# A change to a kernel

A Trainium2 kernel in raw Bass. Each change is traced through the code before it is run; then its result is given, and at the end why.

## The inputs

From the reference program:

~~~python
kernel_name = 'mk_macaron_d2_jaxref_r8_98ced8'
~~~

The reference program's inputs, by name, type and shape:

~~~text
L0_attn_x: float32 [2, 1024, 128]
L0_attn_W_attn: float32 [128, 384]
L0_attn_b_attn: float32 [384]
L0_attn_W_proj: float32 [128, 128]
L0_attn_b_proj: float32 [128]
L0_ffn_gate_w: float32 [8, 128]
L0_ffn_gate_bias: float32 [8]
L0_ffn_w1: float32 [8, 256, 128]
L0_ffn_w2: float32 [8, 128, 256]
L0_ffn_w3: float32 [8, 256, 128]
L0_ffn_sw1: float32 [256, 128]
L0_ffn_sw2: float32 [128, 256]
L0_ffn_sw3: float32 [256, 128]
L1_attn_Wq: float32 [128, 128]
L1_attn_bq: float32 [128]
L1_attn_Wk: float32 [128, 128]
L1_attn_bk: float32 [128]
L1_attn_Wv: float32 [128, 128]
L1_attn_bv: float32 [128]
L1_attn_Wo: float32 [128, 128]
L1_attn_bo: float32 [128]
L1_attn_rel_bias: float32 [32, 16]
L1_attn_W1: float32 [128, 128]
L1_attn_b1: float32 [128]
L1_attn_W2: float32 [128, 128]
L1_attn_b2: float32 [128]
L1_ffn_attn_norm_w: float32 [128]
L1_ffn_ffn_norm_w: float32 [128]
L1_ffn_qkv_w: float32 [128, 1536]
L1_ffn_qkv_b: float32 [1536]
L1_ffn_proj_w: float32 [1024, 128]
L1_ffn_proj_b: float32 [128]
L1_ffn_attn_sink: float32 [16]
L1_ffn_gate_w: float32 [128, 32]
L1_ffn_gate_b: float32 [32]
L1_ffn_W_up: float32 [32, 128, 256]
L1_ffn_W_down: float32 [32, 128, 128]
~~~

## The kernel

This version passes the check below. Parts that the changes do not touch are left out, as marked.

~~~python
import numpy as np
import concourse.bass as bass
from concourse import mybir
from contextlib import ExitStack
F32 = mybir.dt.float32
F32R = mybir.dt.float32r
BF16 = mybir.dt.bfloat16
U32 = mybir.dt.uint32
ACT = mybir.ActivationFunctionType
ALU = mybir.AluOpType
AX = mybir.AxisListType.X
D = 128
B, L = 2, 1024
T = B * L
NC = 512
NCH = T // NC
NT = T // 128
EPS = 1e-5
MASKED = -1e30
def chunk(n, width=NC):
    return slice(n * width, (n + 1) * width)
class Phase:
    cleared = []
    def __init__(self, nc, tag):
        self.nc, self.tag = nc, tag
# ... lines 26 to 36 left out
    def sb(self, name, shape, dt=F32):
        return self.stack.enter_context(self.nc.sbuf_tensor(f"{self.tag}_{name}", shape, dt))
    def ps(self, name, shape=(128, NC), dt=F32):
        return self.stack.enter_context(self.nc.psum_tensor(f"{self.tag}_{name}", list(shape), dt))
    def sem(self, name):
        self.semaphores.append(self.nc.alloc_semaphore(f"{self.tag}_{name}"))
        return self.semaphores[-1]
    def block(self):
        return self.stack.enter_context(self.nc.Block())
class Early:
    def __init__(self, phase, dram, *names):
        self.dram, self.names = dram, names
        self.loaded = phase.sem("early_loaded")
        self.sbuf = {name: phase.sb(name, list(dram[name].shape)) for name in names}
    def load(self, sp):
        for name in self.names:
            sp.dma_start(self.sbuf[name][:], self.dram[name]).then_inc(self.loaded, 16)
# ... lines 54 to 73 left out
def feature_norm(nc, tag, sbuf, src, dst, eps, center=True, weight=None, second=None,
                 early=None):
    with Phase(nc, tag) as p:
# ... lines 77 to 103 left out
        def lay(engine, n, columns, into, done):
            engine.tensor_tensor(
# ... lines 106 to 108 left out
                ALU.mult).then_inc(done[n % 2], 1)
# ... lines 110 to 162 left out
        def _(act):
# ... lines 164 to 167 left out
            def deviations(n):
                act.wait_ge(power_done, n + 1)
                act.activation(dev[:, chunk(n, per_chunk)], power[n % 2][:], ACT.Sqrt,
                               bias=eps_col[:, 0:1], scale=1.0 / D ** 2).then_inc(dev_done, 1)
# ... lines 172 to 188 left out
        def _(dve):
            def centre(n):
                if center:
                    dve.wait_ge(mean_done, n + 1)
                    dve.tensor_tensor(dst[:, chunk(n)], src[:, chunk(n)], mean[n % 2][:],
                                      ALU.subtract).then_inc(centered, 1)
            def inverse(n):
                dve.wait_ge(dev_done, n + 1)
                dve.reciprocal(inv[:, chunk(n, per_chunk)], dev[:, chunk(n, per_chunk)]).then_inc(inv_done, 1)
# ... lines 198 to 202 left out
            def scale(n):
                if second is not None:
                    dve.wait_ge(spread2_done, n + 1)
                    dve.scalar_tensor_tensor(out=second[0][:, chunk(n)], in0=x[:, chunk(n)],
                                             scalar=second[1], in1=spread2[n][:], op0=ALU.mult,
                                             op1=ALU.mult).then_inc(scaled2, 1)
                    dve.wait_ge(scaled2, n + 1)
                dve.wait_ge(spread_done, n + 1)
                if weight is None:
                    dve.tensor_tensor(dst[:, chunk(n)], x[:, chunk(n)], spread[n][:],
                                      ALU.mult).then_inc(scaled, 1)
                else:
                    dve.scalar_tensor_tensor(out=dst[:, chunk(n)], in0=x[:, chunk(n)],
                                             scalar=weight, in1=spread[n][:],
                                             op0=ALU.mult, op1=ALU.mult).then_inc(scaled, 1)
# ... lines 218 to 229 left out
            if second is not None:
                dve.wait_ge(inv_done, NCH)
                dve.wait_ge(column, NCH)
                dve.tensor_tensor(inv2[:], inv[:], inv[:], ALU.mult).then_inc(column, 1)
                dve.wait_ge(column, NCH + 1)
                dve.tensor_tensor(inv2[:], inv2[:], power_sb[:], ALU.mult).then_inc(column, 1)
                dve.wait_ge(dev2_done, 1)
                dve.reciprocal(inv2[:], dev2[:]).then_inc(column, 1)
                dve.wait_ge(column, NCH + 3)
                dve.scalar_tensor_tensor(out=inv2[:], in0=inv2[:], scalar=1.0 / D, in1=inv[:],
                                         op0=ALU.mult, op1=ALU.mult).then_inc(inv2_done, 1)
                dve.wait_ge(inv2_done, 1)
                for n in range(0, NCH, 2):
                    lay(dve, n, inv2, diagonal2, diagonals2)
                scale(0)
# ... lines 245 to 251 stand in the diff
        three = [128, NT, E]
        biased, scores, hit = p.sb("biased", three), p.sb("scores", three), p.sb("hit", three)
        combine = p.sb("combine", three)
        col, total = p.sb("col", [128, NT]), p.sb("total", [128, NT])
        top, place = p.sb("top", [128, NT, 8]), p.sb("place", [128, NT, 8], U32)
        placef, picked = p.sb("placef", [128, NT, 8]), p.sb("picked", [128, NT, 8])
        combine_T, ones = p.sb("combine_T", [E, T]), p.sb("ones", [1, T])
# ... lines 259 to 265 stand in the diff
            return t.unsqueeze(2).to_broadcast([128, NT, E])
        def over_tiles(t):
            return t.unsqueeze(1).to_broadcast([128, NT, E])
        @block.tensor
        def _(pe):
            for t in range(NT):
                mm = pe.matmul(logits[:, t, :], h[:, chunk(t, 128)], gate[:, 0:E], start=True, stop=True)
            mm.then_inc(logits_done, 1)
            pe.wait_ge(combine_done, 1)
            for t in range(NT):
                mm = pe.transpose(turned[t // 4][0:E, chunk(t % 4, 128)], combine[:, t, :],
                                  sbuf["ident"][:])
                if t % 4 == 3:
                    mm.then_inc(turned_done, 1)
# ... lines 280 to 291 stand in the diff
        @block.vector
        def _(dve):
            count = [0]
            def done(instruction):
                count[0] += 1
                instruction.then_inc(vec, 1)
                dve.wait_ge(vec, count[0])
            dve.wait_ge(logits_done, 1)
            if softmax_first:
                done(dve.tensor_reduce(col[:], logits[:], AX, ALU.max))
                dve.tensor_tensor(biased[:], logits[:], over_experts(col[:]),
                                  ALU.subtract).then_inc(shifted, 1)
                dve.wait_ge(exp_done, 1)
                done(dve.tensor_reduce(total[:], scores[:], AX, ALU.add))
                done(dve.reciprocal(total[:], total[:]))
                done(dve.tensor_tensor(scores[:], scores[:], over_experts(total[:]), ALU.mult))
                done(dve.tensor_tensor(biased[:], scores[:], over_tiles(bias), ALU.add))
            else:
                done(dve.tensor_tensor(biased[:], logits[:], over_tiles(bias), ALU.add))
            for t in range(NT):
                count[0] += 1
                dve.max(top[:, t, :], biased[:, t, :]).then_inc(vec, 1)
            for t in range(NT):
                dve.wait_ge(vec, count[0])
                dve.max_index(place[:, t, :], top[:, t, :], biased[:, t, :]).then_inc(vec, 1)
# ... lines 317 to 363 stand in the diff
    CUT_AT, CUT_DOWN_AT = 0, 2
# ... lines 365 to 389 stand in the diff
        block = p.block()
        STEP_CREDIT, EXPERT_CREDIT = 2, 2 * steps
        total = routed + (1 if shared else 0)
        def place(j):
            return j // steps, (j % steps) // halves, j % halves
        def cut_hidden(engine, it, j):
            s = j % SLOTS
            engine.wait_ge(high_done, it * (2 * steps) + j + 1)
            engine.tensor_tensor(low[s][:], hidden[s][:], high[s][:], ALU.subtract
                                 ).then_inc(low_done[j % BY_POOL == BY_POOL - 1], 1)
        def pair_steps(engine, step):
            looped = pairs if shared else pairs - 1
            with engine.Fori(0, looped) as it:
                for j in range(2 * steps):
                    step(it, j, it * 2 + j // steps + 1)
            for j in range(steps if shared else 2 * steps):
                k = looped * 2 + j // steps + 1
# ... lines 407 to 455 stand in the diff
            pe.sem_inc(down_done, EXPERT_CREDIT)
            for n in range(NCH):
                pe.matmul(y[n][:], sbuf["zero_bf"][:, 0:128], sbuf["zero_bf"][:, :], start=True,
                          stop=False, skip_group_check=True)
            def up(it, j):
                slot, n, half = place(j % (2 * steps))
                if j % steps == 0:
                    pe.wait_ge(w_low_done, it * 2 + j // steps + 1 + 2)
                pe.wait_ge(product_done, it * (2 * steps) + j - 1 + STEP_CREDIT)
                for which in range(2):
                    at = slice(half * 256 + which * 128, half * 256 + which * 128 + 128)
                    for part, (a, b) in enumerate([(w_high, h_high), (w_high, h_low), (w_low, h_high)]):
                        mm = pe.matmul(gate_up[j % 2][:, which, :], a[slot][:, at], b[:, chunk(n)],
                                       start=(part == 0), stop=(part == 2))
                mm.then_inc(gate_up_done, 1)
            def down(it, j):
                slot, n, half = place(j)
                if j % steps == 0:
                    pe.wait_ge(down_low_done, it * 2 + slot + 1 + 2)
                if j % BY_POOL == BY_POOL - 1:
                    pe.wait_ge(low_done[1], it * (2 * steps // BY_POOL) + (j + 1) // BY_POOL)
                else:
                    pe.wait_ge(low_done[0], it * (2 * steps - 2 * steps // BY_POOL) + j + 1 - j // BY_POOL)
                for a, b in [(down_high, high), (down_low, high), (down_high, low)]:
                    mm = pe.matmul(y[n][:], a[slot][:, chunk(half, 128)], b[j % SLOTS][:], start=False,
# ... lines 481 to 484 left out
            left = steps if shared else 2 * steps
            def step(it, j, following):
                if not (isinstance(it, int) and j + LEAD >= left):
                    up(it, j + LEAD)
                down(it, j)
            pair_steps(pe, step)
        @block.scalar
        def _(act):
            def silu(it, j):
                act.wait_ge(gate_up_done, it * (2 * steps) + j + 1)
                act.activation(gated[j % SLOTS][:], gate_up[j % 2][:, 0, :], ACT.Silu
                               ).then_inc(silu_done, 1)
            def cut_weights(loaded, k, slot):
                act.wait_ge(w_loaded[slot], loaded * 16)
                act.activation(w_high[slot][:], w[slot][:], ACT.Copy).then_inc(w_high_done, 1)
            def cut_down(loaded, k, slot):
                act.wait_ge(down_loaded[slot], loaded * 16)
                act.wait_ge(down_done, k * steps - steps + EXPERT_CREDIT)
                act.activation(down_high[slot][:], w_down[slot][:], ACT.Copy).then_inc(down_high_done, 1)
            def step(it, j, following):
                if not (isinstance(it, int) and j + 1 == left):
                    silu(it, j + 1)
                act.wait_ge(hidden_done, it * (2 * steps) + j + 1 + EXPERT_CREDIT)
                act.activation(high[j % SLOTS][:], hidden[j % SLOTS][:], ACT.Copy).then_inc(high_done, 1)
                at = (it + 1 + j // steps, following, (j // steps + 1) % 2)
                if following is not None and j % steps == CUT_AT:
                    cut_weights(*at)
# ... lines 512 to 519 stand in the diff
        def _(dve):
            dve.sem_inc(product_done, STEP_CREDIT)
            dve.sem_inc(hidden_done, EXPERT_CREDIT)
            if inner is not None:
                dve.scalar_tensor_tensor(out=x[:], in0=inner[:], scalar=0.5, in1=x[:], op0=ALU.mult,
                                         op1=ALU.add).then_inc(inner_added, 1)
            def step(it, j, following):
                slot, n, half = place(j)
                s = j % SLOTS
                dve.wait_ge(silu_done, it * (2 * steps) + j + 1)
                dve.tensor_tensor(hidden[s][:], gate_up[j % 2][:, 1, :], gated[s][:],
                                  ALU.mult).then_inc(product_done, 1)
                if j % BY_POOL:
                    cut_hidden(dve, it, j - 1)
                if j % steps == 0:
                    dve.wait_ge(share_loaded[slot], it * 16 + 16)
                dve.wait_ge(product_done, it * (2 * steps) + j + 1 + STEP_CREDIT)
                dve.tensor_tensor(hidden[s][:], hidden[s][:], share[slot][:, chunk(n)],
                                  ALU.mult).then_inc(hidden_done, 1)
            pair_steps(dve, step)
            if inner is not None:
                dve.wait_ge(inner_added, 1)
            dve.wait_ge(down_done, total * steps + EXPERT_CREDIT)
            for n in range(NCH):
                dve.scalar_tensor_tensor(out=x[:, chunk(n)], in0=y[n][:], scalar=0.5,
                                         in1=x[:, chunk(n)], op0=ALU.mult,
                                         op1=ALU.add).then_inc(x_done, 1)
            dve.wait_ge(x_done, NCH)
HEADS, KV, DH = 16, 4, 64
REP = HEADS // KV
WINDOW = 128
def window_qkv(nc, tag, h, q, k, v, early):
    ROT, BLOCKS, W_SLOTS = 3, 10, 3
    V_AT = BLOCKS * 256
    with Phase(nc, tag) as p:
# ... lines 555 to 557 left out
        bias, v_bias = early["win_qk_b"], early["win_v_b"]
        w_high = [p.sb(f"w_high{s}", [128, 256], F32R) for s in range(W_SLOTS)]
        w_low = [p.sb(f"w_low{s}", [128, 256], F32R) for s in range(W_SLOTS)]
        h_high, h_low = p.sb("h_high", [128, T], F32R), p.sb("h_low", [128, T], F32R)
# ... lines 562 to 566 left out
        w_high_done, w_low_done = p.sem("w_high_done"), p.sem("w_low_done")
# ... lines 568 to 587 left out
        def _(pe):
# ... lines 589 to 595 left out
            for i, (m, n) in enumerate(items):
                if n == 0:
                    pe.wait_ge(w_low_done, m + 1)
# ... lines 599 to 606 left out
        def _(act):
            for n in range(NCH):
                act.activation(h_high[:, chunk(n)], h[:, chunk(n)], ACT.Copy).then_inc(h_high_done, 1)
            early.wait(act)
            for m in range(BLOCKS):
                if m >= W_SLOTS:
                    act.wait_ge(acc_done, (m - W_SLOTS + 1) * NCH)
                act.activation(w_high[m % W_SLOTS][:], w[:, chunk(m, 256)], ACT.Copy
                               ).then_inc(w_high_done, 1)
        @block.vector
        def _(dve):
            def cut(m):
                dve.wait_ge(w_high_done, m + 1)
                dve.tensor_tensor(w_low[m % W_SLOTS][:], w[:, chunk(m, 256)], w_high[m % W_SLOTS][:],
                                  ALU.subtract).then_inc(w_low_done, 1)
            for n in range(NCH):
                dve.wait_ge(h_high_done, n + 1)
                dve.tensor_tensor(h_low[:, chunk(n)], h[:, chunk(n)], h_high[:, chunk(n)],
                                  ALU.subtract).then_inc(h_low_done, 1)
            early.wait(dve)
            for t in range(NT):
                dve.wait_ge(v_done, t + 1)
                dve.tensor_tensor(v[:, t + 1, :], v_acc[t % 2][:], v_bias[:], ALU.add).then_inc(v_copied, 1)
                if t >= NT - W_SLOTS:
                    cut(t - (NT - W_SLOTS))
            for i, (m, n) in enumerate(items):
# ... lines 633 to 635 left out
                pairs = [(by_cos, cos, cos_done), (by_sin, sin, sin_done)]
                for which, (into, factor, done) in enumerate(pairs):
                    dve.scalar_tensor_tensor(out=into[i % 4][:], in0=acc[i % ROT][:, which, :],
                                             scalar=bias[:, which, m:m + 1], in1=factor[:, chunk(n % 2)],
                                             op0=ALU.add, op1=ALU.mult).then_inc(done, 1)
                if n == 1 and W_SLOTS <= m + W_SLOTS - 1 < BLOCKS:
                    cut(m + W_SLOTS - 1)
            dve.wait_ge(v_copied, NT)
# ... lines 644 to 655 left out
def window_attention(nc, tag, sbuf, dram, q, k, v, spare):
    UNITS = NT * KV
    scale = DH ** -0.5
    with Phase(nc, tag) as p:
        scores = [p.ps(f"scores{s}", [128, REP, 256]) for s in range(2)]
# ... lines 661 to 676 left out
        max_ready, arg_ready, exp_done = p.sem("max_ready"), p.sem("arg_ready"), p.sem("exp_done")
# ... lines 678 to 686 left out
        def _(pe):
            pe.wait_ge(masked, 2)
            def score(u):
# ... lines 690 to 692 left out
                if u >= 2:
                    pe.wait_ge(exp_done, u - 1)
# ... lines 695 to 737 left out
        def _(dve):
# ... lines 739 to 741 left out
            dve.tensor_scalar(sink[:, 1, :], sink[:, 0, :], -1.0, None, ALU.mult).then_inc(negated, 1)
# ... lines 743 to 753 left out
            def less_maximum(u):
                j, s = u % KV, u % 4
                dve.wait_ge(max_ready, u + 1)
                dve.tensor_tensor(sink_arg[s][:], neg_max[s][:], sink[:, 0, REP * j:REP * j + REP],
                                  ALU.add).then_inc(arg_ready, 1)
            def total(u):
                s = u % 4
                dve.wait_ge(exp_done, u + 1)
                dve.tensor_tensor(sums[s][:], sums[s][:], sink_exp[s][:], ALU.add).then_inc(sum_ready, 1)
            def invert(u):
                s = u % 4
                dve.wait_ge(sum_ready, u + 1)
                dve.reciprocal(inv[s][:], sums[s][:]).then_inc(inv_ready, 1)
            def normalize(u):
                dve.wait_ge(inv_ready, u + 1)
                for r in range(REP):
                    done = dve.tensor_scalar(probs[u % 4][:, r, :], probs[u % 4][:, r, :],
                                             inv[u % 4][:, r:r + 1], None, ALU.mult)
                done.then_inc(scaled, 1)
# ... lines 773 to 793 left out
        def _(act):
            def exponentials(u):
                s = u % 4
                act.wait_ge(max_ready, u + 1)
                for r in range(REP):
                    act.activation(probs[s][:, r, :], scores[u % 2][:, r, :], ACT.Exp,
                                   bias=neg_max[s][:, r:r + 1], scale=scale,
                                   accum_out=sums[s][:, r:r + 1])
                act.wait_ge(arg_ready, u + 1)
                act.activation(sink_exp[s][:], sink_arg[s][:], ACT.Exp).then_inc(exp_done, 1)
            def copy(u):
# ... lines 805 to 807 left out
                act.activation(probs_T[u % 4][:, 0, :], turned[:, 0, :], ACT.Copy).then_inc(copied0, 1)
            def copy_out(pair):
                t, half = pair // 2, pair % 2
                act.wait_ge(out_done, pair + 1)
                act.activation(q[:, 4 * half:4 * half + 4, chunk(t, 128)],
                               outs[pair % 2][:].rearrange("p (r c) -> p r c", r=REP),
                               ACT.Copy).then_inc(out_copied, 1)
# ... lines 815 to 824 left out
def project(nc, tag, pieces, early, name, resid, out, load=False):
    count = len(pieces)
    with Phase(nc, tag) as p:
# ... lines 828 to 832 left out
        def _(sp):
            if load:
                early.load(sp)
# ... lines 836 to 844 left out
        def _(dve):
            early.wait(dve)
            for n in range(NCH):
                dve.wait_ge(acc_done, n + 1)
                dve.scalar_tensor_tensor(out=out[:, chunk(n)], in0=acc[n][:], scalar=b[:, 0:1],
                                         in1=resid[:, chunk(n)], op0=ALU.add,
                                         op1=ALU.add).then_inc(added, 1)
            dve.wait_ge(added, NCH)
def window_block(nc, tag, sbuf, dram, x, h):
    with Phase(nc, tag) as p:
        u = p.sb("u", [128, T])
        with Phase(nc, tag + "s") as inner:
            q = inner.sb("q", [128, 8, T])
            k = inner.sb("k", [128, KV, T + 128])
            v = inner.sb("v", [128, NT + 1, KV * DH])
            with Phase(nc, tag + "w") as weights:
                early = Early(weights, dram, "win_qkv_w", "win_qk_b", "win_v_b", "win_cos", "win_sin")
                feature_norm(nc, tag + "n", sbuf, x, u, EPS, second=(h, sbuf["win_norm"][:, 0:1]),
                             early=early)
                window_qkv(nc, tag + "q", h, q, k, v, early)
            window_attention(nc, tag + "a", sbuf, dram, q, k, v, h)
            with Phase(nc, tag + "v") as weights:
# ... lines 867 to 876 stand in the diff
GROUPS = B * NH // 4
MAX_ROW = 96
SLOTS, LOADS = 3, 2 * PARTS
GRANULE_TILES = L // 128
def transform(nc, tag, h, early, name, out):
    with Phase(nc, tag) as p:
        acc = [p.ps(f"acc{s}") for s in range(4)]
        w, b = early[name + "_w"], early[name + "_b"]
        acc_done, copied = p.sem("acc_done"), p.sem("copied")
        block = p.block()
        @block.tensor
        def _(pe):
# ... lines 889 to 892 left out
        def _(act):
            early.wait(act)
            for i in range(NCH):
                act.wait_ge(acc_done, i + 1)
                act.activation(out[:, chunk(i)], acc[i][:], ACT.Identity, bias=b[:, 0:1]).then_inc(copied, 1)
class Narrow:
    def __init__(self, phase, dram, positions_split):
        self.dram, self.positions_split = dram, positions_split
        self.unstored = [(m, i) for m in range(2) for i in range(PARTS)]
        self.stores = 0
        self.q_slot = [phase.sb(f"q_slot{s}", [128, 2, 4, NC], BF16) for s in range(3)]
        self.k_slot = [phase.sb(f"k_slot{s}", [128, 4, L], BF16) for s in range(3)]
        self.v_aug = phase.sb("v_aug", [128, GROUPS, GRANULE_TILES, 128])
        self.v_heads = self.v_aug[:].rearrange("p g k (e c) -> p g k e c", e=4)
        self.q_parts = phase.sb("q_parts", [128, PARTS, T], BF16)
        self.k_parts = phase.sb("k_parts", [128, PARTS, T], BF16)
        self.stored, self.v_stored = phase.sem("parts_stored"), phase.sem("v_stored")
        self.set, self.bias_stored = phase.sem("slots_set"), phase.sem("bias_stored")
        self.sets = 0
        self.slot_loaded = [phase.sem(f"slot_loaded{s}") for s in range(SLOTS)]
# ... lines 913 to 935 left out
    def load(self, sp, group):
        n, s = group * 4, group % SLOTS
        for i in range(PARTS):
            sp.dma_start(self.k_slot[s][24 * i:24 * i + 24, :, :],
                         self.dram["k_parts"][n:n + 4, :, :, :].rearrange("n i d t -> (i d) n t")
                         ).then_inc(self.slot_loaded[s], 16)
            sp.dma_start(self.q_slot[s][24 * i:24 * i + 24, :, :, :].rearrange("r e h q -> r e (h q)"),
                         self.dram["q_parts"][i, :, :, n:n + 4, :].rearrange("d e n q -> d e (n q)")
                         .unsqueeze(0).to_broadcast([PARTS, HD, 2, 4 * NC])
                         ).then_inc(self.slot_loaded[s], 16)
    def memset(self, pool, into, value):
        if self.sets:
            pool.wait_ge(self.set, self.sets)
        pool.memset(into, value).then_inc(self.set, 1)
        self.sets += 1
# ... lines 951 to 960 left out
def qkv_in_parts(nc, tag, dram, narrow, h, early, name, v):
    ROT = 6
    positions_split = narrow.positions_split
    order = ([2] if v is not None else []) + [0, 1]
    VALUES = NCH if v is not None else 0
    items = [(m, n) for m in order for n in range(NCH)]
    with Phase(nc, tag) as p:
# ... lines 968 to 971 left out
        cut = [p.sem(f"cut{i}") for i in range(PARTS)]
        left = [p.sem(f"left{i}") for i in range(PARTS)]
        block = p.block()
        parts = [narrow.q_parts, narrow.k_parts]
# ... lines 976 to 1017 left out
        def _(dve):
            early.wait(dve)
            for i in range(VALUES, len(items) + PARTS - 1):
                if i < len(items):
# ... lines 1022 to 1025 left out
                    dve.tensor_scalar(rest[i % ROT][:], acc[i % ROT][:], b[:, m:m + 1], None,
                                      ALU.add).then_inc(left[0], 1)
                for piece in range(1, PARTS):
                    k = i - piece
                    if k in pieces:
                        dve.wait_ge(cut[piece - 1], k - VALUES + 1)
                        dve.wait_ge(left[piece - 1], k - VALUES + 1)
                        dve.tensor_tensor(rest[k % ROT][:], rest[k % ROT][:], part(k, piece - 1),
                                          ALU.subtract).then_inc(left[piece], 1)
def narrow_attention(nc, tag, sbuf, dram, narrow, causal):
# ... lines 1036 to 1061 left out
    def due(u):
# ... lines 1063 to 1065 left out
        done, whole = (sum(unit[3] + 32 for unit in units[:u]), sum(unit[3] + 32 for unit in units))
# ... lines 1067 to 1078 left out
    with Phase(nc, tag) as p:
# ... lines 1080 to 1096 left out
        compared, cut = p.sem("compared"), p.sem("cut")
        rows_set = [p.sem(f"rows_set{qh}") for qh in range(2)]
        e_done, exp_done, pv_done = p.sem("e_done"), p.sem("exp_done"), p.sem("pv_done")
# ... lines 1100 to 1136 left out
        def _(pool):
# ... lines 1138 to 1141 left out
            def cut_maxima(half):
                into = max_parts[half % 2]
# ... lines 1144 to 1146 left out
                pool.tensor_copy(into[:, 0, :], rest[:]).then_inc(cut, 1)
                pool.wait_ge(cut, 4 * half + 1)
                pool.tensor_tensor(rest1[:], rest[:], into[:, 0, :], ALU.subtract).then_inc(cut, 1)
                pool.wait_ge(cut, 4 * half + 2)
                pool.tensor_copy(into[:, 1, :], rest1[:]).then_inc(cut, 1)
                pool.wait_ge(cut, 4 * half + 3)
                pool.tensor_tensor(into[:, 2, :], rest1[:], into[:, 1, :], ALU.subtract).then_inc(cut, 1)
# ... lines 1154 to 1166 left out
        def _(pe):
            pe.wait_ge(prepared, 2 if causal else 1)
            def first_pass(m):
# ... lines 1170 to 1180 left out
                hh, k0, width = items[m][2:]
# ... lines 1182 to 1188 left out
            def scores(u, pair):
                half, kt, lo, width = units[u]
# ... lines 1191 to 1200 left out
            def values(u):
                half, kt, lo, width = units[u]
# ... lines 1203 to 1219 left out
            for u in range(NU):
                share = list(range(dues[u], dues[u + 1]))
# ... lines 1222 to 1230 left out
        def _(dve):
            for m in range(NI):
# ... lines 1233 to 1241 left out
                hh, k0, width = items[m][2:]
                col = qh * 16 + hh * 4 + qt % 4
# ... lines 1244 to 1255 left out
        def _(act):
            def exponentials(u):
                width = units[u][3]
# ... lines 1259 to 1274 left out
def narrow_values(nc, tag, h, narrow, early):
    with Phase(nc, tag) as p:
# ... lines 1277 to 1298 left out
        def _(dve):
            early.wait(dve)
            for t in range(NT):
                b_at, kt = t // GRANULE_TILES, t % GRANULE_TILES
                dve.wait_ge(acc_done, t + 1)
                dve.tensor_tensor(heads[:, 4 * b_at:4 * b_at + 4, kt, :, 0:HD],
                                  acc[t % 4][:].rearrange("p (g e d) -> p g e d", g=4, e=4),
                                  b[:].rearrange("p (g e d) -> p g e d", g=4, e=4),
                                  ALU.add).then_inc(copied, 1)
def collect_heads(nc, tag, dram, att, positions_split, add=None):
    with Phase(nc, tag) as p:
# ... lines 1310 to 1319 left out
        def _(sp):
            sp.dma_start(compact[:], heads_out[:, HD, :]).then_inc(compact_loaded, 16)
            for into, source in sources:
# ... lines 1323 to 1332 left out
                for b in range(B):
# ... lines 1334 to 1336 left out
                    sp.dma_start(into[:, chunk(b, L)], rows).then_inc(loaded, 16)
        @block.vector
        def _(dve):
            dve.wait_ge(compact_loaded, 16)
            dve.reciprocal(compact[:], compact[:]).then_inc(inverted, 1)
            dve.wait_ge(loaded, 16 * count)
            dve.tensor_tensor(att[:], att[:], inverse[:], ALU.mult).then_inc(scaled, 1)
            dve.wait_ge(scaled, 1)
            if add is not None:
                dve.tensor_tensor(att[:], att[:], extra[:], ALU.add).then_inc(scaled, 1)
# ... lines 1347 to 1360 left out
SPAN = 3 * 128 - 1
def turn_values(nc, tag, sbuf, dram, narrow, v_true):
    width = 2 * SPAN + 2
    with Phase(nc, tag) as p:
# ... lines 1365 to 1367 left out
        loaded, done, copied = p.sem("loaded"), p.sem("done"), p.sem("copied")
# ... lines 1369 to 1393 left out
        def _(pe):
# ... lines 1395 to 1399 left out
            for t in range(2 * NT):
# ... lines 1401 to 1405 left out
                pe.transpose(acc[t % 4][:], src[:, (t % NT) // 8, chunk(t % 8, 128)],
                             sbuf["ident"][:]).then_inc(done, 1)
        @block.scalar
        def _(act):
            act.wait_ge(table_done, 2)
            act.activation(table[:, 0:NC], table_acc[:, 0, :], ACT.Copy).then_inc(table_copied, 1)
            act.activation(table[:, NC:width], table_acc[:, 1, 0:width - NC], ACT.Copy).then_inc(table_copied, 1)
# ... lines 1413 to 1418 left out
        def _(dve):
            for t in range(2 * NT):
                b, kt = (t % NT) // 8, t % 8
                dve.wait_ge(done, t + 1)
# ... lines 1423 to 1428 left out
def relative_bias(nc, tag, sbuf, dram, narrow, v_true, out):
    with Phase(nc, tag) as p:
# ... lines 1431 to 1434 left out
        after = p.sb("after", [128, B, 6, 128])
        before = p.sb("before", [128, B, 6, 128])
# ... lines 1437 to 1443 left out
        width = 2 * SPAN + 2
# ... lines 1445 to 1447 left out
        def _(sp):
# ... lines 1449 to 1458 left out
            sp.wait_ge(out_copied, NT)
# ... lines 1460 to 1495 left out
        def _(pool):
            for i in range(6):
                for s, sums in enumerate((after, before)):
# ... lines 1499 to 1502 left out
                    else:
                        pool.wait_ge(summed[s], i)
                        pool.tensor_tensor(sums[:, :, at, :], sums[:, :, at + 1 if s == 0 else at - 1, :],
                                           v[:, :, tile, :], ALU.add).then_inc(summed[s], 1)
        @block.scalar
        def _(act):
            while narrow.unstored:
                narrow.store_part(act)
            for t in range(NT):
                b, qt = t // 8, t % 8
                act.wait_ge(turn_done, t + 1)
                act.activation(out[:, chunk(b, L)].rearrange("p (c t) -> p c t", c=NH)[:, :, chunk(qt, 8)],
                               turned[t % 2][:].rearrange("p (t c) -> p c t", c=NH),
                               ACT.Copy).then_inc(out_copied, 1)
# ... lines 1517 to 1525 left out
def add_to(nc, tag, x, y):
    with Phase(nc, tag) as p:
# ... lines 1528 to 1530 left out
        def _(dve):
            dve.tensor_tensor(x[:], x[:], y[:], ALU.add).then_inc(added, 1)
            dve.wait_ge(added, 1)
def encoder_block(nc, tag, sbuf, dram, x, h):
    with Phase(nc, tag) as outer:
        u = outer.sb("u", [128, T])
# ... lines 1537 to 1539 left out
        with Phase(nc, tag + "a") as p:
            narrow = Narrow(p, dram, positions_split=True)
            qkv_in_parts(nc, tag + "q", dram, narrow, u, early, "enc_qkv", h)
            with Phase(nc, tag + "c") as inner:
                v_true = inner.sb("v_true", [128, B, 8, 128])
                turn_values(nc, tag + "d", sbuf, dram, narrow, v_true)
                relative_bias(nc, tag + "e", sbuf, dram, narrow, v_true, h)
            narrow_attention(nc, tag + "x", sbuf, dram, narrow, causal=False)
        collect_heads(nc, tag + "y", dram, h, True, dram["bias_out"])
        project(nc, tag + "z", [h], early, "enc_o", u, u)
        feature_norm(nc, tag + "f", sbuf, u, u, 0.0)
        transform(nc, tag + "h", u, early, "enc_1", h)
        project(nc, tag + "i", [h], early, "enc_2", u, u)
        feature_norm(nc, tag + "j", sbuf, u, u, 0.0)
        add_to(nc, tag + "k", x, u)
# ... lines 1555 to 1564 stand in the diff
    with ExitStack() as stack:
        sbuf = {}
        for name, shape, dt in [
            ("x", [128, T], F32), ("ident", [128, 128], F32), ("mean_w", [128, 128], F32),
            ("zero_bf", [128, NC], BF16), ("iota", [128, 32], F32),
            ("moe_gate", [128, 8], F32), ("moe_bias", [128, 8], F32),
            ("win_norm", [128, 2], F32), ("win_gate", [128, 32], F32), ("win_gate_b", [128, 32], F32),
        ]:
            sbuf[name] = stack.enter_context(nc.sbuf_tensor(name, shape, dt))
        x = sbuf["x"]
        load_constants(nc, dram, sbuf)
        h = stack.enter_context(nc.sbuf_tensor("h", [128, T], F32))
        mixture(nc, "f1", sbuf, dram, x, h)
# ... lines 1578 to 1589 left out
def host_arrays(i):
    a = {}
    f = lambda v: np.ascontiguousarray(v, dtype=np.float32)
    a["x"] = f(np.asarray(i["L0_attn_x"]).reshape(T, D).T)
    a["ident"] = f(np.eye(128))
    a["iota"] = f(np.tile(np.arange(32), (128, 1)))
    a["moe_gate"] = f(np.asarray(i["L0_ffn_gate_w"]).T)
    a["moe_bias"] = f(np.tile(np.asarray(i["L0_ffn_gate_bias"]), (128, 1)))
# ... lines 1598 to 1644 left out
    before, own = np.where(ki >= qi, 0.0, MASKED), np.where(ki <= qi, 0.0, MASKED)
# ... lines 1646 to 1653 left out
    a["win_gate"], a["win_gate_b"] = f(g("gate_w")), f(np.tile(g("gate_b"), (128, 1)))
    up = g("W_up")
# ... lines 1656 to 1663 left out
    dram = {name: nc.dram_tensor(f"in_{name}", list(a.shape), mybir.dt.from_np(a.dtype),
                                 kind="ExternalInput").ap() for name, a in arrays.items()}
    for name, (shape, dt) in SCRATCH.items():
        dram[name] = nc.dram_tensor(f"scratch_{name}", shape, dt).ap()
# ... lines 1668 to 1674 left out
    dram, out = declare(nc, arrays)
# ... lines 1676 to 1678 left out
~~~

## The check

Each version is built for the chip and then run in the instruction-level simulator with its race detector on. The run must end, and the outputs must be finite and agree with the reference within bounds. A version can fail by a data race, a semaphore race, a deadlock, NaN or inf, wrong values, a read of memory that it has not written, or a refusal by the build. The simulator fills memory that was never written with NaN and refuses most reads of bytes that still belong to an earlier tile. The race detector takes semaphore waits and drains, with what follows from them, as order. Queue order serves between TensorE's matmuls and transposes, except in the row-tile case below; on another engine it does not order a compute instruction's write after an earlier compute instruction's read, whatever the distance. It also counts as data races, when nothing orders them, two engines on one PSUM bank and 32-partition quadrant, reads included; two matmuls from different row tiles of one tiling mode into one bank and quadrant; and two Pool instructions in which different Q7 cores both read or both write the same 16 partitions, the cores being counted from each operand's start partition. A wait on an engine's compute instruction covers its earlier compute instructions. Most reads of SBUF or PSUM bytes last written under another tensor's name are refused, padding included.

## Change 1, to the kernel above

~~~diff
--- before.py
+++ after.py
@@ -245,7 +245,53 @@
             for n in range(1, NCH):
                 scale(n)
             dve.wait_ge(scaled, NCH)
-def router(nc, tag, sbuf, h, cut_h, gate, bias, combine_dram, E, K, softmax_first):
+class ExpertParts:
+    def __init__(self, phase, weights, halves):
+        self.weights = weights
+        self.width, self.down_width = halves * 256, halves * 128
+        self.h_high, self.h_low = phase.sb("h_high", [128, T], F32R), phase.sb("h_low", [128, T], F32R)
+        self.w = [phase.sb(f"w{s}", [128, self.width]) for s in range(2)]
+        self.w_down = [phase.sb(f"w_down{s}", [128, self.down_width]) for s in range(2)]
+        self.w_high = [phase.sb(f"w_high{s}", [128, self.width], F32R) for s in range(2)]
+        self.w_low = [phase.sb(f"w_low{s}", [128, self.width], F32R) for s in range(2)]
+        self.down_high = [phase.sb(f"down_high{s}", [128, self.down_width], F32R) for s in range(2)]
+        self.down_low = [phase.sb(f"down_low{s}", [128, self.down_width], F32R) for s in range(2)]
+        self.w_loaded = [phase.sem(f"w_loaded{s}") for s in range(2)]
+        self.down_loaded = [phase.sem(f"down_loaded{s}") for s in range(2)]
+        self.w_high_done, self.w_low_done = phase.sem("w_high_done"), phase.sem("w_low_done")
+        self.down_high_done, self.down_low_done = phase.sem("down_high_done"), phase.sem("down_low_done")
+    def load(self, sp, k, slot):
+        sp.wait_ge(self.w_low_done, k + 1)
+        sp.dma_start(self.w[slot][:], self.weights[bass.ds(k, 1), :, 0:self.width].rearrange(
+            "e p c -> (e p) c")).then_inc(self.w_loaded[slot], 16)
+        sp.wait_ge(self.down_low_done, k + 1)
+        sp.dma_start(self.w_down[slot][:], self.weights[bass.ds(k, 1), :, self.width:].rearrange(
+            "e p c -> (e p) c")).then_inc(self.down_loaded[slot], 16)
+    def load_first(self, sp):
+        sp.dma_start(self.w[0][:], self.weights[0, :, 0:self.width]).then_inc(self.w_loaded[0], 16)
+        sp.dma_start(self.w_down[0][:], self.weights[0, :, self.width:]).then_inc(self.down_loaded[0], 16)
+    def high_of_first(self, act):
+        act.wait_ge(self.w_loaded[0], 16)
+        act.activation(self.w_high[0][:], self.w[0][:], ACT.Copy).then_inc(self.w_high_done, 1)
+        act.wait_ge(self.down_loaded[0], 16)
+        act.activation(self.down_high[0][:], self.w_down[0][:], ACT.Copy).then_inc(self.down_high_done, 1)
+    def low_of_first(self, pool):
+        pool.sem_inc(self.w_low_done, 2)
+        pool.sem_inc(self.down_low_done, 2)
+        self.cut_weights(pool, 0, 0)
+        self.cut_down(pool, 0, 0)
+        pool.wait_ge(self.w_low_done, 3)
+        pool.wait_ge(self.down_low_done, 3)
+    def cut_weights(self, pool, k, slot):
+        pool.wait_ge(self.w_high_done, k + 1)
+        pool.tensor_tensor(self.w_low[slot][:], self.w[slot][:], self.w_high[slot][:], ALU.subtract
+                           ).then_inc(self.w_low_done, 1)
+    def cut_down(self, pool, k, slot):
+        pool.wait_ge(self.down_high_done, k + 1)
+        pool.tensor_tensor(self.down_low[slot][:], self.w_down[slot][:], self.down_high[slot][:],
+                           ALU.subtract).then_inc(self.down_low_done, 1)
+SMALLEST = 2.0 ** -126
+def router(nc, tag, sbuf, h, parts, gate, bias, combine_dram, E, K, softmax_first):
     with Phase(nc, tag) as p:
         logits = p.ps("logits", [128, NT, E])
         turned = [p.ps(f"turned{n}") for n in range(NCH)]
@@ -259,7 +305,7 @@
         logits_done, vec, exp_done = p.sem("logits_done"), p.sem("vec"), p.sem("exp_done")
         combine_done, turned_done = p.sem("combine_done"), p.sem("turned_done")
         copied, stored, shifted = p.sem("copied"), p.sem("stored"), p.sem("shifted")
-        ones_set = p.sem("ones_set")
+        ones_set, all_shifted = p.sem("ones_set"), p.sem("all_shifted")
         high_done, low_done = p.sem("high_done"), p.sem("low_done")
         block = p.block()
         def over_experts(t):
@@ -280,12 +326,15 @@
         @block.scalar
         def _(act):
             for n in range(NCH):
-                act.activation(cut_h[0][:, chunk(n)], h[:, chunk(n)], ACT.Copy).then_inc(high_done, 1)
+                act.activation(parts.h_high[:, chunk(n)], h[:, chunk(n)], ACT.Copy).then_inc(high_done, 1)
+            parts.high_of_first(act)
             act.wait_ge(shifted, 1)
             if softmax_first:
                 act.activation(scores[:], biased[:], ACT.Exp).then_inc(exp_done, 1)
             else:
-                act.activation(picked[:, :, 0:K], top[:, :, 0:K], ACT.Exp).then_inc(exp_done, 1)
+                act.activation(picked[:, :, 0:K], picked[:, :, 0:K], ACT.Exp).then_inc(exp_done, 1)
+                act.wait_ge(all_shifted, 1)
+                act.activation(scores[:], scores[:], ACT.Exp).then_inc(exp_done, 1)
             for n in range(NCH):
                 act.wait_ge(turned_done, n + 1)
                 act.activation(combine_T[:, chunk(n)], turned[n][0:E, :], ACT.Copy).then_inc(copied, 1)
@@ -317,47 +366,55 @@
             count[0] += NT
             dve.wait_ge(vec, count[0])
             done(dve.tensor_copy(placef[:], place[:]))
-            if not softmax_first:
-                done(dve.tensor_copy(col[:], top[:, :, 0]))
-                dve.tensor_tensor(top[:, :, 0:K], top[:, :, 0:K],
-                                  col[:].unsqueeze(2).to_broadcast([128, NT, K]),
-                                  ALU.subtract).then_inc(shifted, 1)
-                dve.wait_ge(exp_done, 1)
-                done(dve.tensor_reduce(total[:], picked[:, :, 0:K], AX, ALU.add))
-                done(dve.reciprocal(total[:], total[:]))
-                done(dve.tensor_tensor(picked[:, :, 0:K], picked[:, :, 0:K],
-                                       total[:].unsqueeze(2).to_broadcast([128, NT, K]), ALU.mult))
-            for k in range(K):
-                into = combine if k == 0 else hit
-                done(dve.tensor_tensor(into[:], over_tiles(sbuf["iota"][:, 0:E]),
-                                       over_experts(placef[:, :, k]), ALU.is_equal))
-                weight = scores[:] if softmax_first else over_experts(picked[:, :, k])
-                done(dve.tensor_tensor(into[:], into[:], weight, ALU.mult))
-                if 0 < k < K - 1:
-                    done(dve.tensor_tensor(combine[:], combine[:], hit[:], ALU.add))
-            dve.tensor_tensor(combine[:], combine[:], hit[:], ALU.add).then_inc(combine_done, 1)
+            if softmax_first:
+                for k in range(K):
+                    into = combine if k == 0 else hit
+                    done(dve.tensor_tensor(into[:], over_tiles(sbuf["iota"][:, 0:E]),
+                                           over_experts(placef[:, :, k]), ALU.is_equal))
+                    done(dve.tensor_tensor(into[:], into[:], scores[:], ALU.mult))
+                dve.tensor_tensor(combine[:], combine[:], hit[:], ALU.add).then_inc(combine_done, 1)
+                return
+            done(dve.tensor_copy(col[:], top[:, :, 0]))
+            dve.tensor_tensor(picked[:, :, 0:K], top[:, :, 0:K],
+                              col[:].unsqueeze(2).to_broadcast([128, NT, K]),
+                              ALU.subtract).then_inc(shifted, 1)
+            dve.tensor_tensor(scores[:], biased[:], over_experts(col[:]), ALU.subtract
+                              ).then_inc(all_shifted, 1)
+            done(dve.tensor_tensor(hit[:], over_tiles(sbuf["iota"][:, 0:E]), over_experts(placef[:, :, K - 1]),
+                                   ALU.is_gt))
+            done(dve.tensor_tensor(biased[:], biased[:], over_experts(top[:, :, K - 1]), ALU.subtract))
+            done(dve.scalar_tensor_tensor(out=combine[:].rearrange("p t e -> p (t e)"),
+                                          in0=hit[:].rearrange("p t e -> p (t e)"), scalar=SMALLEST,
+                                          in1=biased[:].rearrange("p t e -> p (t e)"), op0=ALU.mult,
+                                          op1=ALU.is_le))
+            dve.wait_ge(exp_done, 1)
+            done(dve.tensor_reduce(total[:], picked[:, :, 0:K], AX, ALU.add))
+            done(dve.reciprocal(total[:], total[:]))
+            done(dve.tensor_tensor(combine[:], combine[:], over_experts(total[:]), ALU.mult))
+            dve.wait_ge(exp_done, 2)
+            dve.tensor_tensor(combine[:], combine[:], scores[:], ALU.mult).then_inc(combine_done, 1)
         @block.gpsimd
         def _(pool):
-            pool.memset(ones[:], 1.0).then_inc(ones_set, 1)
-            pool.wait_ge(ones_set, 1)
+            if softmax_first:
+                pool.memset(ones[:], 1.0).then_inc(ones_set, 1)
+                pool.wait_ge(ones_set, 1)
             for n in range(NCH):
                 pool.wait_ge(high_done, n + 1)
-                pool.tensor_tensor(cut_h[1][:, chunk(n)], h[:, chunk(n)], cut_h[0][:, chunk(n)],
+                pool.tensor_tensor(parts.h_low[:, chunk(n)], h[:, chunk(n)], parts.h_high[:, chunk(n)],
                                    ALU.subtract).then_inc(low_done, 1)
+            parts.low_of_first(pool)
             pool.wait_ge(low_done, NCH)
         @block.sync
         def _(sp):
+            parts.load_first(sp)
             if softmax_first:
                 sp.wait_ge(ones_set, 1)
                 sp.dma_start(combine_dram[E:E + 1, :], ones[:]).then_inc(stored, 16)
             sp.wait_ge(copied, NCH)
             sp.dma_start(combine_dram[0:E, :], combine_T[:]).then_inc(stored, 16)
             sp.wait_ge(stored, 32 if softmax_first else 16)
-def cut_parts(phase):
-    return phase.sb("h_high", [128, T], F32R), phase.sb("h_low", [128, T], F32R)
-def experts(nc, tag, sbuf, cut_h, x, weights, combine_dram, halves, routed, shared, inner=None):
+def experts(nc, tag, sbuf, parts, x, combine_dram, halves, routed, shared, inner=None):
     steps = NCH * halves
-    width, down_width = halves * 256, halves * 128
     pairs = routed // 2
     LEAD, SLOTS = 3, 4
     BY_POOL = 4
@@ -365,25 +422,20 @@
     with Phase(nc, tag) as p:
         y = [p.ps(f"y{n}") for n in range(NCH)]
         gate_up = [p.ps(f"gate_up{s}", [128, 2, NC]) for s in range(2)]
-        w = [p.sb(f"w{s}", [128, width]) for s in range(2)]
-        w_down = [p.sb(f"w_down{s}", [128, down_width]) for s in range(2)]
-        w_high = [p.sb(f"w_high{s}", [128, width], F32R) for s in range(2)]
-        w_low = [p.sb(f"w_low{s}", [128, width], F32R) for s in range(2)]
-        down_high = [p.sb(f"down_high{s}", [128, down_width], F32R) for s in range(2)]
-        down_low = [p.sb(f"down_low{s}", [128, down_width], F32R) for s in range(2)]
-        h_high, h_low = cut_h
+        w, w_down, w_high, w_low = parts.w, parts.w_down, parts.w_high, parts.w_low
+        down_high, down_low = parts.down_high, parts.down_low
+        h_high, h_low = parts.h_high, parts.h_low
         share = [p.sb(f"share{s}", [128, T]) for s in range(2)]
         gated = [p.sb(f"gated{s}", [128, NC]) for s in range(SLOTS)]
         hidden = [p.sb(f"hidden{s}", [128, NC]) for s in range(SLOTS)]
         high = [p.sb(f"high{s}", [128, NC], F32R) for s in range(SLOTS)]
         low = [p.sb(f"low{s}", [128, NC], F32R) for s in range(SLOTS)]
-        w_loaded = [p.sem(f"w_loaded{s}") for s in range(2)]
-        down_loaded = [p.sem(f"down_loaded{s}") for s in range(2)]
+        w_loaded, down_loaded = parts.w_loaded, parts.down_loaded
         share_loaded = [p.sem(f"share_loaded{s}") for s in range(2)]
-        w_high_done, w_low_done = p.sem("w_high_done"), p.sem("w_low_done")
+        w_high_done, w_low_done = parts.w_high_done, parts.w_low_done
         gate_up_done, silu_done = p.sem("gate_up_done"), p.sem("silu_done")
         product_done, hidden_done, down_done = p.sem("product_done"), p.sem("hidden_done"), p.sem("down_done")
-        down_high_done, down_low_done = p.sem("down_high_done"), p.sem("down_low_done")
+        down_high_done, down_low_done = parts.down_high_done, parts.down_low_done
         high_done, inner_added = p.sem("high_done"), p.sem("inner_added")
         low_done = [p.sem("low_done_by_vector"), p.sem("low_done_by_pool")]
         x_done = p.sem("x_done")
@@ -407,49 +459,29 @@
                 step(looped, j, k if k < total else None)
         @block.sync
         def _(sp):
-            def load_weights(k, slot):
-                sp.wait_ge(w_low_done, k - 1 + 2)
-                sp.dma_start(w[slot][:], weights[bass.ds(k, 1), :, 0:width].rearrange(
-                    "e p c -> (e p) c")).then_inc(w_loaded[slot], 16)
-            def load_down(k, slot):
-                sp.wait_ge(down_low_done, k - 1 + 2)
-                sp.dma_start(w_down[slot][:], weights[bass.ds(k, 1), :, width:].rearrange(
-                    "e p c -> (e p) c")).then_inc(down_loaded[slot], 16)
-            def load_share(it, slot):
-                sp.wait_ge(hidden_done, it * (2 * steps) + (slot - 1) * steps + EXPERT_CREDIT)
-                sp.dma_start(share[slot][:], combine_dram[bass.ds(it * 2 + slot, 1), :].to_broadcast(
+            def load_share(k, slot):
+                sp.wait_ge(hidden_done, (k - 1) * steps + EXPERT_CREDIT)
+                sp.dma_start(share[slot][:], combine_dram[bass.ds(k, 1), :].to_broadcast(
                     [128, T])).then_inc(share_loaded[slot], 16)
-            with sp.Fori(0, pairs) as it:
-                for slot in range(2):
-                    load_weights(it * 2 + slot, slot)
-                    load_down(it * 2 + slot, slot)
-                    load_share(it, slot)
-            if shared:
-                load_weights(routed, 0)
-                load_down(routed, 0)
-                load_share(pairs, 0)
+            sp.dma_start(share[0][:], combine_dram[0:1, :].to_broadcast([128, T])
+                         ).then_inc(share_loaded[0], 16)
+            with sp.Fori(0, pairs - 1) as it:
+                for after in (1, 2):
+                    parts.load(sp, it * 2 + after, after % 2)
+                    load_share(it * 2 + after, after % 2)
+            for k in range(routed - 1, total):
+                parts.load(sp, k, k % 2)
+                load_share(k, k % 2)
         @block.gpsimd
         def _(pool):
-            pool.sem_inc(w_low_done, 2)
-            pool.sem_inc(down_low_done, 2)
-            def cut_weights(k, slot):
-                pool.wait_ge(w_high_done, k + 1)
-                pool.tensor_tensor(w_low[slot][:], w[slot][:], w_high[slot][:], ALU.subtract
-                                   ).then_inc(w_low_done, 1)
-            def cut_down(k, slot):
-                pool.wait_ge(down_high_done, k + 1)
-                pool.tensor_tensor(down_low[slot][:], w_down[slot][:], down_high[slot][:], ALU.subtract
-                                   ).then_inc(down_low_done, 1)
             def step(it, j, following):
                 slot = (j // steps + 1) % 2
                 if following is not None and j % steps == CUT_AT:
-                    cut_weights(following, slot)
+                    parts.cut_weights(pool, following, slot)
                 if following is not None and j % steps == CUT_DOWN_AT:
-                    cut_down(following, slot)
+                    parts.cut_down(pool, following, slot)
                 if j % BY_POOL == BY_POOL - 1:
                     cut_hidden(pool, it, j)
-            cut_weights(0, 0)
-            cut_down(0, 0)
             pair_steps(pool, step)
         @block.tensor
         def _(pe):
@@ -512,8 +544,6 @@
                 if following is not None and j % steps == CUT_DOWN_AT:
                     cut_down(*at)
             left = steps if shared else 2 * steps
-            cut_weights(1, 0, 0)
-            cut_down(1, 0, 0)
             silu(0, 0)
             pair_steps(act, step)
         @block.vector
@@ -867,10 +897,10 @@
                 early = Early(weights, dram, "win_proj_w", "win_proj_b")
                 project(nc, tag + "p", [q[:, c, :] for c in range(8)], early, "win_proj", u, u, load=True)
         feature_norm(nc, tag + "o", sbuf, u, h, EPS, center=False, weight=sbuf["win_norm"][:, 1:2])
-        cut_h = cut_parts(p)
-        router(nc, tag + "r", sbuf, h, cut_h, sbuf["win_gate"], sbuf["win_gate_b"][:], dram["combine32"],
+        parts = ExpertParts(p, dram["win_experts"], halves=1)
+        router(nc, tag + "r", sbuf, h, parts, sbuf["win_gate"], sbuf["win_gate_b"][:], dram["combine32"],
                32, 4, False)
-        experts(nc, tag + "e", sbuf, cut_h, x, dram["win_experts"], dram["combine32"], halves=1,
+        experts(nc, tag + "e", sbuf, parts, x, dram["combine32"], halves=1,
                 routed=32, shared=False, inner=u)
 NH, HD = 16, 8
 PARTS = 3
@@ -1555,10 +1585,10 @@
 def mixture(nc, tag, sbuf, dram, x, h):
     feature_norm(nc, tag + "n", sbuf, x, h, EPS)
     with Phase(nc, tag) as p:
-        cut_h = cut_parts(p)
-        router(nc, tag + "r", sbuf, h, cut_h, sbuf["moe_gate"], sbuf["moe_bias"][:], dram["combine8"],
+        parts = ExpertParts(p, dram["moe_w"], halves=2)
+        router(nc, tag + "r", sbuf, h, parts, sbuf["moe_gate"], sbuf["moe_bias"][:], dram["combine8"],
                8, 2, True)
-        experts(nc, tag + "e", sbuf, cut_h, x, dram["moe_w"], dram["combine8"], halves=2, routed=8,
+        experts(nc, tag + "e", sbuf, parts, x, dram["combine8"], halves=2, routed=8,
                 shared=True)
 def build(nc, dram, out):
     Phase.cleared = []
~~~

### Trace

1. Hunks in order.
   - `ExpertParts` is new. It owns `h_high`, `h_low`, the two-slot weight buffers and eight semaphores, all in the caller's phase, with load and cut methods.
   - `router` takes `parts` and gains `all_shifted`.
   - The router's scalar block adds `high_of_first`, and its non-softmax exponentials work in place on `picked` and on `scores`.
   - The router's vector block builds `combine` for the non-softmax case by a threshold. The softmax path returns early.
   - The router's gpsimd block sets `ones` only for softmax and adds `low_of_first`. Its sync block adds `load_first`.
   - `experts` aliases the parts' buffers and semaphores. Its sync loop is rotated by one expert, and its first cuts are removed from Pool and ScalarE.
   - The two callers pass `parts`.

2. First weights: who fills them, and who is held until they land? `load_first` raises `w_loaded[0]` and `down_loaded[0]` to 16. ScalarE waits `w_loaded[0], 16`, writes `w_high[0]` and raises `w_high_done` to 1. It then waits `down_loaded[0], 16` and writes `down_high[0]`. Pool waits `w_high_done, k + 1` = 1 and writes `w_low[0]`, taking `w_low_done` from 2 to 3, and the down side goes the same way. Pool then waits for 3 on both. The full 16 is what the Trainium skill's DMA page requires before data counts as landed, so every byte is written and signalled before the router ends.

3. Can the credit be confused with the real increment? `pool.sem_inc(self.w_low_done, 2)` and one tensor increment total 3. In the router the only wait on it is for 3, which needs both. In `experts` it already stands at 3. There is no alternative way to meet either wait.

4. Sync loop in `experts`, with routed=8, shared, steps = 4*2 = 8, pairs = 4. Expert 0's share goes first, with `share_loaded[0]` = 16.
   - Trip it=0 gives k=1 (slot 1) and k=2 (slot 0). For k=1, `w_low_done >= 2` holds. The share wait is `(k - 1) * steps + EXPERT_CREDIT` = 16, met by the vector credit.
   - For k=2, `w_low_done >= 3` means expert 0's cut is done. That was the last read of `w[0]`, since the cut itself follows `w_high`. The share waits for 24, meaning expert 0's eight steps have finished with `share[0]`.
   - The middle trip it=1 gives k=3, 4. The last, it=2, gives k=5, 6.
   - The tail `range(routed - 1, total)` gives k=7 in slot 1 and k=8 in slot 0. Every expert 0..8 is loaded once.

5. Window case: routed=32, total 32, pairs 16. The loop's last trip is it=14 with k=29, 30, and the tail is k=31 in slot 1. The highest index in the loop is 30, inside 32 rows. Slot 0 gets 16 loads, 256 in all. The last vector wait is `it * 16 + 16` with it=15, also 256. For the shared case slot 0 has k=0,2,4,6,8, giving 80, against it=4: 80.

6. Do the ScalarE counts survive the removed first cuts? `at = (it + 1 + j // steps, following, ...)`. At it=0, j=0 it waits `w_loaded[1] >= 16`, which is k=1. At j=steps it waits `w_loaded[0] >= 32`, which is `load_first` plus k=2. The removed `cut_down(1, 0, 0)` waited only for a credit. `down_high[0]` has no earlier reader in this phase, so nothing is lost. PE's first waits, `0 + 0 + 1 + 2` = 3 on both low semaphores, are already met.

7. Could SP block ahead of something it feeds? At k=2 it stalls on hidden step 8 of expert 0. That needs share 0 and expert 0's parts, both already issued. The cut of k=1 needs k=1's loads, issued before. The next stall, k=3, needs expert 1 finished, which is loaded. No cycle forms.

8. Non-softmax vector chain. `picked` is written and raises `shifted`; then `scores` is written from `biased` and raises `all_shifted`; then `hit` goes through `done`. Next `biased` is overwritten in place. Does anything order that write after the read of `biased` by the `scores` instruction? VectorE's queue does not, but `done(hit)` ends with `dve.wait_ge(vec, count[0])` on a later instruction, which covers the earlier ones. ScalarE does not read `biased` on this path. That hazard is covered.

9. In-place exponentials. ScalarE waits `shifted` before `picked` and `all_shifted` before `scores`, raising `exp_done` to 1 and then 2. VectorE waits 1 before reducing `picked` and 2 before reading `scores`. Both increments come from one strict-FIFO engine, so value 1 means `picked`. The `combine` product follows `done` of the scaling, and `combine_done` releases the transposes.

10. Values. `scores` becomes exp(biased - max), and `total` is the sum over the top four. The mask is `hit*SMALLEST <= biased - top[3]`. For index at or below the fourth place it selects difference >= 0. For a later index it needs at least 2^-126, so a tie after the chosen index is excluded. The top values come from `biased` itself, so the fourth expert's difference is exactly 0 and its own `hit` is 0: selected. Only a subnormal gap could misjudge, and float32 logits of ordinary size do not leave one. The result equals the former one-hot sum.

11. Softmax path with K=2: k=0 fills `combine`, k=1 fills `hit`, each with a `done`. The final add raises `combine_done`, and the `return` skips only the other branch. `ones_set` is waited on by SP only where Pool sets it.

12. Operand legality. The flattened `hit`, `biased` and `combine` are contiguous SBUF tensors starting at partition 0, with a scalar immediate. Pool touches SBUF only. For `share[0]` at the start of `experts`, SP had waited `stored` (32 or 16) in the router, so the DRAM rows it reads had landed. Space: with halves=2 the parts take 16 + 18 KiB and `experts` 48 KiB more, far from the limit.

13. Lifetime. The parts' semaphores and buffers belong to the caller's phase and outlive both inner ones. Phase entry and exit are left out; `Early` and `Narrow` show the same outer ownership, but the clearing itself cannot be read here.

14. No fault was found. The riskiest new access is the in-place overwrite of `biased` after `scores` reads it, closed by the wait inside `done(hit)`. Next is the reload of `w[0]` for k=2, closed by `sp.wait_ge(self.w_low_done, k + 1)`. The forecast is a pass, with remaining doubt on the unseen phase clearing.

Verdict before the run: it passes the check (chance of passing: 85 in 100).

### Result

The version passed the check. It also gave the right result on a Trainium2 chip.

## Why change 1 passed

A near version failed with a data race:

~~~text
RaceCondition: Single-core race (core 0)
WRITE(f1e_share0) without proper synchronization with prior op WRITE(f1e_share0) that updates f1e_share_loaded0 to 16, but this WRITE only waited on f1e_share_loaded0 >= 0. Both are SDMA packets (numbered per (queue, engine) ring, over the whole run, in the order their producers registered them): prior is packets on HWDGE queue of SP (qSPDynamicHW) engines 0,1,2,3,4,5,6,7,8,9,10,11,12,13,14,15 (#12 on engine 0); current is packets on HWDGE queue of SP (qSPDynamicHW) engines 0,1,2,3,4,5,6,7,8,9,10,11,12,13,14,15 (#18 on engine 0): same ring (engine 0), but no packet from #12 up to (not includin [cut]
[cut]
~~~

From that version to this one:

~~~diff
--- before.py
+++ after.py
@@ -461,5 +461,5 @@
         def _(sp):
             def load_share(k, slot):
-                sp.wait_ge(hidden_done, (k - 2) * steps + EXPERT_CREDIT)
+                sp.wait_ge(hidden_done, (k - 1) * steps + EXPERT_CREDIT)
                 sp.dma_start(share[slot][:], combine_dram[bass.ds(k, 1), :].to_broadcast(
                     [128, T])).then_inc(share_loaded[slot], 16)
~~~

The easiest place to break was the rewritten share loop: `share[0]` is now filled before the loop, and the first trip refills it for k=2. What keeps it right is `sp.wait_ge(hidden_done, (k - 1) * steps + EXPERT_CREDIT)`.

In phase `f1e`, steps = 8 and `EXPERT_CREDIT` = 16. For k=2 the wait is 24. VectorE supplies 16 as credit; the other 8 are expert 0's `hidden_done` increments. Before the first of these VectorE runs `dve.wait_ge(share_loaded[slot], it * 16 + 16)`, so the first load has landed, and the eighth is the last read of `share[0]`.

With `(k - 2)` the wait for k=2 is 16, met by the credit alone. The refill is then ordered neither after the first load nor after its readers. The message names that pair: two writes of `f1e_share0`, the first taking `f1e_share_loaded0` to 16, the second having waited only for 0. That these are k=0 and k=2 is read from the code.

Both went through SP's queue on the same engines. The deciding rule, from the Trainium skill's DMA page, is that sharing a queue does not order two DMAs' writes to the same bytes; a completion wait does. For k=1 the passing wait is 16, the credit alone, and that is right because slot 1 is still unused.

The trace in hindsight. Step 4 decided it: "The share waits for 24, meaning expert 0's eight steps have finished with `share[0]`". It did not add that 24 also proves the first load landed, the very pair in the message. Step 14 ranked the overwrite of `biased` and the reload of `w[0]` above this refill.

Step 6 is false in "waited only for a credit": `cut_down` also has `act.wait_ge(down_loaded[slot], loaded * 16)`, which is 16 for that call. Step 2 shows the same wait kept.

Step 13 rested on left-out phase clearing; the pass settles that for the simulator. The chip run gave the right result.

To carry over. When a load loop is rotated so that a buffer's first fill moves ahead of it, recompute the first refill's wait without the credit: it must include a step that waited for the first fill and the last read of that slot.
